# A change to a kernel

A Trainium2 kernel in Tile. Each change is traced through the code before it is run; then its result is given, and at the end why.

## The inputs

The reference program's inputs, by name, type and shape:

~~~text
x: float32 [16, 1024, 256]
adj: int32 [1024, 1024]
L0_gnn_W: float32 [256, 256]
L0_gnn_a: float32 [128]
L1_gnn_W: float32 [256, 256]
L1_gnn_a: float32 [512, 1]
L2_gnn_W: float32 [256, 256]
L2_gnn_a: float32 [4, 128]
L3_gnn_W: float32 [256, 256]
L3_gnn_a: float32 [512, 1]
~~~

## The kernel

This version passes the check below.

~~~python
import math
from contextlib import ExitStack
import concourse.bass as bass
import concourse.tile as tile
from concourse import mybir
from concourse._compat import with_exitstack
from concourse.masks import make_identity
F32 = mybir.dt.float32
BF16 = mybir.dt.bfloat16
I32 = mybir.dt.int32
U8 = mybir.dt.uint8
AF = mybir.ActivationFunctionType
ALU = mybir.AluOpType
AX = mybir.AxisListType
PSUM = bass.MemoryType.PSUM
P = 128
EPS = 1e-5
SHIFT = 60.0
EXP_SHIFT = math.exp(SHIFT)
STREAMS = 4
WBUFS = 19
PREPARATION = (0, 0, 1, 2, 3, 3, 4, 4, 5, 5, 5, 5, 6, 6, 7, 7, 8, 9)
LAYERS = [
    (4, 0.2, 0, 0),
    (1, 0.2, 0, 0),
    (4, 0.2, 128, 1),
    (1, 0.01, 0, 1),
]
@with_exitstack
def kernel_body(ctx: ExitStack, tc: tile.TileContext, x, adj, ws, avs, out):
    nc = tc.nc
    B, N, F = x.shape
    C = N // P
    K = F // P
    HALF = C // 2
    const = ctx.enter_context(tc.tile_pool(name="const", bufs=1))
    ident = const.tile([P, P], F32, name="ident")
    make_identity(nc, ident)
    neghalf = const.tile([P, C], F32, name="neghalf")
    nc.gpsimd.memset(neghalf, -0.5)
    half1 = const.tile([P, 1], F32, name="half1")
    nc.gpsimd.memset(half1, 0.5)
    ones = const.tile([P, P], F32, name="ones")
    nc.gpsimd.memset(ones, 1.0)
    masks = [const.tile([P, C, N], U8, name=f"mask{i}") for i in range(2)]
    wx = []
    for l, (H, _, _, _) in enumerate(LAYERS):
        wx.append(const.tile([P, K, F + 2 * H], F32, name=f"wx{l}"))
    nbias = [const.tile([P, 1], F32, name=f"nbias{l}") for l in range(len(LAYERS))]
    rbias = [const.tile([P, 1], F32, name=f"rbias{l}") for l in range(len(LAYERS))]
    with tc.tile_pool(name="wprep", bufs=2) as wp, tc.tile_pool(
        name="wpsum", bufs=2, space=PSUM
    ) as wps:
        for l, (H, slope, hs, _) in enumerate(LAYERS):
            D = F // H
            nc.sync.dma_start(out=wx[l][:, :, 0:F], in_=ws[l].rearrange("(k p) f -> p k f", p=P))
            a_bc = wp.tile([P, 2, H, D], F32, name="a_bc")
            for part in range(2):
                nc.scalar.dma_start(
                    out=a_bc[:, part],
                    in_=bass.AP(tensor=avs[l].tensor, offset=avs[l].offset + part * D,
                                ap=[[0, P], [hs, H], [1, D]]),
                )
            for k in range(K):
                for part in range(2):
                    prod = wp.tile([P, H, D], F32, name="prod")
                    nc.vector.tensor_mul(
                        prod, wx[l][:, k, 0:F].rearrange("p (h d) -> p h d", h=H), a_bc[:, part])
                    nc.vector.tensor_reduce(
                        wx[l][:, k, F + part * H:F + (part + 1) * H], prod, AX.X, ALU.add)
            sq = wp.tile([P, K, H], F32, name="sq")
            wd = wx[l][:, :, F + H:F + 2 * H]
            nc.vector.tensor_tensor(sq, wd, wd, op=ALU.mult)
            pn = wps.tile([P, H], F32, name="pn")
            for k in range(K):
                nc.tensor.matmul(pn, lhsT=ones, rhs=sq[:, k, :], start=(k == 0),
                                 stop=(k == K - 1))
            bound = wp.tile([P, 1], F32, name="bound")
            nc.vector.tensor_reduce(bound, pn, AX.X, ALU.max)
            nc.gpsimd.tensor_tensor(bound, bound, half1, op=ALU.pow)
            nc.vector.tensor_scalar(nbias[l], bound, -16.01 * slope, None, op0=ALU.mult)
            nc.vector.tensor_scalar(rbias[l], bound, -16.01 * (1.0 - slope), SHIFT,
                                    op0=ALU.mult, op1=ALU.add)
    with tc.tile_pool(name="mprep", bufs=2) as mp, tc.tile_pool(
        name="mpsum", bufs=2, space=PSUM
    ) as mps:
        identb = mp.tile([P, P], BF16, name="identb", bufs=1)
        nc.vector.tensor_copy(identb, ident)
        for ic in range(C):
            a_raw = mp.tile([P, N], I32, name="a_raw")
            nc.sync.dma_start(out=a_raw, in_=adj[ic * P:(ic + 1) * P, :])
            sgn = mp.tile([P, N], BF16, name="sgn")
            nc.vector.tensor_scalar(sgn, a_raw, -1.0, 1.0, op0=ALU.max, op1=ALU.min)
            pm = mps.tile([P, C, P], BF16, name="pm")
            for jc in range(C):
                nc.tensor.transpose(pm[:, jc, :], sgn[:, jc * P:(jc + 1) * P], identb)
            for m, op in ((0, ALU.is_gt), (1, ALU.not_equal)):
                nc.vector.tensor_scalar(masks[m][:, :, ic * P:(ic + 1) * P], pm, 0.0, None, op0=op)
    xpool = ctx.enter_context(tc.tile_pool(name="xpool", bufs=STREAMS))
    prep = ctx.enter_context(tc.tile_pool(name="prep", bufs=2))
    small = ctx.enter_context(tc.tile_pool(name="small", bufs=4))
    work = ctx.enter_context(tc.tile_pool(name="work", bufs=2))
    ps_g = ctx.enter_context(tc.tile_pool(name="ps_g", bufs=2, space=PSUM))
    ps_acc = ctx.enter_context(tc.tile_pool(name="ps_acc", bufs=2, space=PSUM))
    dram = ctx.enter_context(tc.tile_pool(name="dram", bufs=4, space=bass.MemoryType.DRAM))
    ps_p = ctx.enter_context(tc.tile_pool(name="ps_p", bufs=2, space=PSUM))
    L = len(LAYERS)
    steps = order_of_steps(B, L)
    xs = {}
    state = [dict() for _ in steps]
    def load(b):
        xs[b] = xpool.tile([P, C, F], F32, name="x")
        nc.sync.dma_start(out=xs[b], in_=x[b].rearrange("(c p) f -> p c f", p=P))
    def preparation(n):
        b, l = steps[n]
        H, slope, _, _ = LAYERS[l]
        D = F // H
        st = state[n]
        def stats(half):
            if half == 0:
                st["mv"] = small.tile([P, C, 2], F32, name="mv")
                st["bn"] = small.tile([P, C, 6], F32, name="bn")
            for c in range(half * HALF, (half + 1) * HALF):
                nc.vector.bn_stats(st["bn"][:, c, :], xs[b][:, c, :])
                nc.vector.bn_aggr(st["mv"][:, c, :], st["bn"][:, c, :])
            if half == 1:
                rstd = st["rstd"] = small.tile([P, C], F32, name="rstd")
                nc.gpsimd.tensor_scalar(rstd, st["mv"][:, :, 1], EPS, None, op0=ALU.add)
                nc.gpsimd.tensor_tensor(rstd, rstd, neghalf, op=ALU.pow)
                shift = st["shift"] = small.tile([P, C], F32, name="shift")
                nc.gpsimd.tensor_tensor(shift, st["mv"][:, :, 0], rstd, op=ALU.mult)
                nc.gpsimd.tensor_scalar(shift, shift, -1.0, None, op0=ALU.mult)
        def normalise(half):
            xn = st["xn", half] = prep.tile([P, HALF, F], F32, name="t4", bufs=3)
            for q in range(HALF):
                c = half * HALF + q
                nc.scalar.activation(xn[:, q, :], xs[b][:, c, :], AF.Identity,
                                     bias=st["shift"][:, c:c + 1], scale=st["rstd"][:, c:c + 1])
        def transpose(half, k):
            if k == 0:
                st["hT", half] = prep.tile([P, K, HALF * P], F32, name="hT")
            pt = ps_p.tile([P, HALF, P], F32, name="pp")
            for q in range(HALF):
                nc.tensor.transpose(pt[:, q, :], st["xn", half][:, q, k * P:(k + 1) * P], ident)
            nc.scalar.activation(st["hT", half][:, k, :], pt.rearrange("p q i -> p (q i)"),
                                 AF.Relu)
        def project(c):
            if c == 0:
                st["whx"] = prep.tile([P, C, H, D + 1], F32, name="whx", bufs=3)
                st["sd"] = small.tile([P, C, 2 * H], F32, name="sd")
            whx = st["whx"]
            half, q = divmod(c, HALF)
            pw = ps_p.tile([P, F + 2 * H], F32, name="pp")
            for k in range(K):
                nc.tensor.matmul(pw, lhsT=st["hT", half][:, k, q * P:(q + 1) * P],
                                 rhs=wx[l][:, k, :], start=(k == 0), stop=(k == K - 1))
            nc.scalar.activation(whx[:, c, :, D], pw[:, F + H:F + 2 * H], AF.Exp, bias=nbias[l],
                                 scale=slope)
            nc.scalar.activation(st["sd"][:, c, :], pw[:, F:F + 2 * H], AF.Copy)
            if H == 1:
                nc.scalar.activation(whx[:, c, 0, 0:D], pw[:, 0:D], AF.Copy,
                                     scale=whx[:, c, 0, D:D + 1])
            else:
                nc.scalar.activation(whx[:, c, :, 0:D],
                                     pw[:, 0:F].rearrange("p (h d) -> p h d", h=H), AF.Copy)
                nc.gpsimd.tensor_tensor(whx[:, c, :, 0:D], whx[:, c, :, 0:D],
                                        whx[:, c, :, D:D + 1].to_broadcast([P, H, D]),
                                        op=ALU.mult)
        def factors():
            sd = st["sd"]
            rcol = st["rcol"] = small.tile([P, C, H], F32, name="rcol")
            nc.scalar.activation(rcol, sd[:, :, H:2 * H], AF.Exp, bias=rbias[l],
                                 scale=1.0 - slope)
            gcol = st["gcol"] = small.tile([P, C, H], F32, name="gcol")
            nc.scalar.activation(gcol, sd[:, :, 0:H], AF.Exp, bias=rbias[l],
                                 scale=-(1.0 - slope))
            nc.gpsimd.tensor_scalar(gcol, gcol, EXP_SHIFT, None, op0=ALU.min)
        def rows():
            pt = ps_p.tile([C * H, P], F32, name="pp")
            nc.tensor.transpose(pt, st["gcol"].rearrange("p c h -> p (c h)"), ident)
            gT = small.tile([C * H, P], F32, name="gT", bufs=2)
            nc.scalar.activation(gT, pt, AF.Copy)
            st["grow"] = dram.tile([H, C, P], F32, name="grow")
            nc.sync.dma_start(out=st["grow"].rearrange("h c i -> c h i"), in_=gT)
        out = [lambda: stats(0), lambda: stats(1), lambda: normalise(0), lambda: normalise(1)]
        for half in range(2):
            out += [lambda half=half, k=k: transpose(half, k) for k in range(K)]
            out += [lambda c=c: project(c) for c in range(half * HALF, (half + 1) * HALF)]
        return list(zip(PREPARATION, out + [factors, rows], strict=True))
    def fetch(n, h):
        gs = state[n]["gs", h] = work.tile([P, N], F32, name="gs", bufs=2)
        nc.sync.dma_start(out=gs, in_=state[n]["grow"][h].rearrange("c i -> (c i)")
                          .partition_broadcast(P))
    def broadcast(n, h):
        g = state[n]["g", h] = ps_g.tile([P, N], F32, name="g")
        nc.scalar.activation(g, state[n]["gs", h], AF.Copy)
    def weights(n, h, jc):
        w = state[n]["w", h, jc] = work.tile([P, N], F32, name="w", bufs=WBUFS)
        nc.vector.scalar_tensor_tensor(w, state[n]["g", h], state[n]["rcol"][:, jc, h:h + 1],
                                       masks[LAYERS[steps[n][1]][3]][:, jc, :],
                                       op0=ALU.max, op1=ALU.mult)
    def aggregate(n, h, i0, per):
        H = LAYERS[steps[n][1]][0]
        D = F // H
        st = state[n]
        if h == 0 and i0 == 0:
            st["y"] = work.tile([P, C, H, D + 1], F32, name="y")
        acc = ps_acc.tile([P, per, D + 1], F32, name="acc")
        cols = P // 2 if H > 1 else P
        for q in range(per):
            for jc in range(C):
                for o in range((i0 + q) * P, (i0 + q + 1) * P, cols):
                    nc.tensor.matmul(acc[o % P:o % P + cols, q, :],
                                     lhsT=st["w", h, jc][:, o:o + cols],
                                     rhs=st["whx"][:, jc, h, :], start=(jc == 0),
                                     stop=(jc == C - 1))
        nc.scalar.activation(st["y"][:, i0:i0 + per, h, :], acc, AF.Copy)
    def finish(n):
        b, l = steps[n]
        H = LAYERS[l][0]
        D = F // H
        st = state[n]
        def views(half):
            s = slice(half * HALF, (half + 1) * HALF)
            return (xs[b][:, s, :].rearrange("p c (h d) -> p (c h) d", h=H),
                    st["y"][:, s, :, 0:D].rearrange("p c h d -> p (c h) d"),
                    st["r"][:, s, :].rearrange("p c h -> p (c h)"))
        def divide():
            st["r"] = small.tile([P, C, H], F32, name="r")
            nc.vector.reciprocal(st["r"], st["y"][:, :, :, D])
        def scaled(half):
            xh, yh, r = views(half)
            nc.gpsimd.tensor_tensor(yh, yh, r[:, :, None].to_broadcast([P, HALF * H, D]),
                                    op=ALU.mult)
            if l < L - 1:
                e = st["e", half] = prep.tile([P, HALF * H, D], F32, name="t4", bufs=3)
                nc.gpsimd.tensor_scalar(e, yh, 0.0, -3.0e38, op0=ALU.min, op1=ALU.max)
        def exponential(half):
            if l < L - 1:
                nc.scalar.activation(st["e", half], st["e", half], AF.Exp)
        def add(half):
            xh, yh, r = views(half)
            if l < L - 1:
                e = st["e", half]
                nc.vector.scalar_tensor_tensor(e, e, -1.0, yh, op0=ALU.add, op1=ALU.max)
                nc.gpsimd.tensor_add(xh, xh, e)
                return
            nc.vector.scalar_tensor_tensor(xh, yh, 0.0, xh, op0=ALU.max, op1=ALU.add)
            nc.sync.dma_start(
                out=out[b, half * HALF * P:(half + 1) * HALF * P, :].rearrange(
                    "(c p) f -> p c f", p=P), in_=xs[b][:, half * HALF:(half + 1) * HALF, :])
            if half == 1 and b + STREAMS < B:
                load(b + STREAMS)
        return [(0, divide), (0, lambda: scaled(0)), (1, lambda: scaled(1)),
                (1, lambda: exponential(0)), (2, lambda: exponential(1)),
                (2, lambda: add(0)), (3, lambda: add(1))]
    def groups(n):
        if LAYERS[steps[n][1]][0] == 1:
            return [(0, i, 1) for i in range(C)]
        return [(h, i, HALF) for h in range(LAYERS[steps[n][1]][0]) for i in (0, HALF)]
    tiles = [(n, h, jc) for n, (b, l) in enumerate(steps) for h in range(LAYERS[l][0])
             for jc in range(C)]
    place = {t: i for i, t in enumerate(tiles)}
    done = {"tiles": 0, "g": 0, "gs": 0, "free": 0, "prepared": 0, "wanted": 0}
    agenda = []
    def prepare(upto):
        while agenda and (agenda[0][0] <= upto or agenda[0][1] < done["wanted"]):
            _, n, piece, last = agenda.pop(0)
            piece()
            if last:
                done["prepared"] = n + 1
                fetch_heads()
    def plan(n, at):
        new = preparation(n)
        agenda.extend((at + k, n, piece, i == len(new) - 1) for i, (k, piece) in enumerate(new))
        agenda.sort(key=lambda a: a[:2])
    def fetch_heads():
        while done["gs"] < min(done["g"] + 2 * C, len(tiles)):
            n, h, _ = tiles[done["gs"]]
            if n >= done["prepared"]:
                break
            fetch(n, h)
            done["gs"] += C
    def emit_tiles(upto, must=False):
        while done["tiles"] < min(upto, len(tiles)):
            i = done["tiles"]
            while done["g"] <= min(i + C // 2, len(tiles) - 1):
                n, h, _ = tiles[done["g"]]
                if n >= done["prepared"]:
                    if i < done["g"] or not must:
                        break
                    done["wanted"] = n + 1
                    prepare(-1)
                broadcast(n, h)
                done["g"] += C
                fetch_heads()
            if i >= done["g"]:
                return
            weights(*tiles[i])
            done["tiles"] += 1
    for b in range(STREAMS):
        load(b)
    ready_at = [-1] * len(steps)
    last = {}
    for n, (b, l) in enumerate(steps):
        ready_at[n] = last.get(b % STREAMS, -9)
        last[b % STREAMS] = n
    for n in range(2):
        plan(n, -99)
        prepare(0)
    ending = []
    with tc.manual_schedule():
        for n in range(len(steps)):
            for k, (h, i0, per) in enumerate(groups(n)):
                if n + 2 < len(steps) and k == (0 if ready_at[n + 2] < n - 1 else 4):
                    plan(n + 2, 8 * n + k)
                emit_tiles(place[n, h, C - 1] + 1, must=True)
                aggregate(n, h, i0, per)
                if i0 + per == C:
                    done["free"] = place[n, h, C - 1] + 1
                while ending and ending[0][0] <= k:
                    ending.pop(0)[1]()
                prepare(8 * n + k)
                ahead = 4 if per > 1 else 2
                emit_tiles(min(done["tiles"] + ahead, done["free"] + WBUFS))
            for _, piece in ending:
                piece()
            ending = finish(n)
        for _, piece in ending:
            piece()
def order_of_steps(B, L):
    depth = B // STREAMS * L
    one = [[(k // L * STREAMS + s, k % L) for k in range(depth)] for s in range(STREAMS)]
    at = [0] * STREAMS
    turns = [0, 1, 2, 0, 3, 2] + [0, 1, 2, 3] * depth
    steps = []
    for s in turns:
        if at[s] < depth:
            steps.append(one[s][at[s]])
            at[s] += 1
    return steps
_OUT = ((16, 1024, 256), "float32")
def kernel(**inputs):
    import numpy as np
    import concourse.bacc as bacc
    from concourse.bass_utils import run_bass_kernel_spmd
    nc = bacc.Bacc("TRN2", target_bir_lowering=False, num_devices=1)
    arrays, aps = {}, {}
    for name, a in inputs.items():
        a = np.ascontiguousarray(a)
        arrays[f"in_{name}"] = a
        aps[name] = nc.dram_tensor(f"in_{name}", a.shape, mybir.dt.from_np(a.dtype),
                                   kind="ExternalInput").ap()
    out = nc.dram_tensor("out_0", _OUT[0], mybir.dt.from_np(np.dtype(_OUT[1])),
                         kind="ExternalOutput").ap()
    with tile.TileContext(nc) as tc:
        kernel_body(tc, aps["x"], aps["adj"], [aps[f"L{l}_gnn_W"] for l in range(4)],
                         [aps[f"L{l}_gnn_a"] for l in range(4)], out)
    r = run_bass_kernel_spmd(nc, [arrays], core_ids=[0])
    return r.results[0]["out_0"]
~~~

## The check

Each version is built for the chip and then run in the instruction-level simulator with its race detector on. The run must end, and the outputs must be finite and agree with the reference within bounds. A version can fail by a data race, a semaphore race, a deadlock, NaN or inf, wrong values, a read of memory that it has not written, or a refusal by the build. The simulator fills memory that was never written with NaN and refuses most reads of bytes that still belong to an earlier tile. Tile gives a tile its slot at its first write; tiles of one tag take their slots in the order in which the code first writes them, while other ready work may be reordered; a deadlock over slots is found when the kernel is built.

## Change 1, to the kernel above

~~~diff
--- before.py
+++ after.py
@@ -18,8 +18,11 @@
 SHIFT = 60.0
 EXP_SHIFT = math.exp(SHIFT)
 STREAMS = 4
-WBUFS = 19
-PREPARATION = (0, 0, 1, 2, 3, 3, 4, 4, 5, 5, 5, 5, 6, 6, 7, 7, 8, 9)
+WBUFS = 17
+PREPARATION = {
+    1: (0, (0, 0, 2, 3, 4, 4, 5, 5, 6, 6, 6, 6, 7, 7, 8, 8, 9, 10, 10, 12)),
+    4: (-4, (0, 0, 2, 3, 4, 4, 7, 7, 7, 7, 7, 7, 9, 9, 9, 9, 10, 11, 11, 13)),
+}
 LAYERS = [
     (4, 0.2, 0, 0),
     (1, 0.2, 0, 0),
@@ -96,7 +99,7 @@
                 nc.tensor.transpose(pm[:, jc, :], sgn[:, jc * P:(jc + 1) * P], identb)
             for m, op in ((0, ALU.is_gt), (1, ALU.not_equal)):
                 nc.vector.tensor_scalar(masks[m][:, :, ic * P:(ic + 1) * P], pm, 0.0, None, op0=op)
-    xpool = ctx.enter_context(tc.tile_pool(name="xpool", bufs=STREAMS))
+    xpool = ctx.enter_context(tc.tile_pool(name="xpool", bufs=STREAMS + 1))
     prep = ctx.enter_context(tc.tile_pool(name="prep", bufs=2))
     small = ctx.enter_context(tc.tile_pool(name="small", bufs=4))
     work = ctx.enter_context(tc.tile_pool(name="work", bufs=2))
@@ -109,7 +112,6 @@
     xs = {}
     state = [dict() for _ in steps]
     def load(b):
-        xs[b] = xpool.tile([P, C, F], F32, name="x")
         nc.sync.dma_start(out=xs[b], in_=x[b].rearrange("(c p) f -> p c f", p=P))
     def preparation(n):
         b, l = steps[n]
@@ -131,7 +133,7 @@
                 nc.gpsimd.tensor_tensor(shift, st["mv"][:, :, 0], rstd, op=ALU.mult)
                 nc.gpsimd.tensor_scalar(shift, shift, -1.0, None, op0=ALU.mult)
         def normalise(half):
-            xn = st["xn", half] = prep.tile([P, HALF, F], F32, name="t4", bufs=3)
+            xn = st["xn", half] = prep.tile([P, HALF, F], F32, name="xn")
             for q in range(HALF):
                 c = half * HALF + q
                 nc.scalar.activation(xn[:, q, :], xs[b][:, c, :], AF.Identity,
@@ -186,19 +188,31 @@
         for half in range(2):
             out += [lambda half=half, k=k: transpose(half, k) for k in range(K)]
             out += [lambda c=c: project(c) for c in range(half * HALF, (half + 1) * HALF)]
-        return list(zip(PREPARATION, out + [factors, rows], strict=True))
+        begin, at = PREPARATION[H]
+        begin = max(begin + 8 * (n - 2), ready[n]) if n > 1 else -99
+        return [(begin + k, piece) for k, piece in
+                zip(at, out + [factors, rows, lambda: fetch_heads(n + 1), lambda: None],
+                    strict=True)]
     def fetch(n, h):
-        gs = state[n]["gs", h] = work.tile([P, N], F32, name="gs", bufs=2)
+        gs = state[n]["gs", h] = work.tile([P, N], F32, name="gs", bufs=1)
         nc.sync.dma_start(out=gs, in_=state[n]["grow"][h].rearrange("c i -> (c i)")
                           .partition_broadcast(P))
     def broadcast(n, h):
         g = state[n]["g", h] = ps_g.tile([P, N], F32, name="g")
         nc.scalar.activation(g, state[n]["gs", h], AF.Copy)
-    def weights(n, h, jc):
-        w = state[n]["w", h, jc] = work.tile([P, N], F32, name="w", bufs=WBUFS)
-        nc.vector.scalar_tensor_tensor(w, state[n]["g", h], state[n]["rcol"][:, jc, h:h + 1],
-                                       masks[LAYERS[steps[n][1]][3]][:, jc, :],
-                                       op0=ALU.max, op1=ALU.mult)
+    def weights(n, h, t):
+        H, _, _, mask = LAYERS[steps[n][1]]
+        st = state[n]
+        w = work.tile([P, N], F32, name="w", bufs=WBUFS)
+        if H > 1:
+            parts = [(t, 0, N)]
+        else:
+            parts = [(t % HALF * 2 + i, t // HALF * (N // 2), N // 2) for i in range(2)]
+        for i, (jc, o, size) in enumerate(parts):
+            st["w", h, jc, o] = w[:, i * size:(i + 1) * size]
+            nc.vector.scalar_tensor_tensor(
+                st["w", h, jc, o], st["g", h][:, o:o + size], st["rcol"][:, jc, h:h + 1],
+                masks[mask][:, jc, o:o + size], op0=ALU.max, op1=ALU.mult)
     def aggregate(n, h, i0, per):
         H = LAYERS[steps[n][1]][0]
         D = F // H
@@ -207,11 +221,12 @@
             st["y"] = work.tile([P, C, H, D + 1], F32, name="y")
         acc = ps_acc.tile([P, per, D + 1], F32, name="acc")
         cols = P // 2 if H > 1 else P
+        origin = 0 if H > 1 else i0 // HALF * (N // 2)
         for q in range(per):
             for jc in range(C):
                 for o in range((i0 + q) * P, (i0 + q + 1) * P, cols):
                     nc.tensor.matmul(acc[o % P:o % P + cols, q, :],
-                                     lhsT=st["w", h, jc][:, o:o + cols],
+                                     lhsT=st["w", h, jc, origin][:, o - origin:o - origin + cols],
                                      rhs=st["whx"][:, jc, h, :], start=(jc == 0),
                                      stop=(jc == C - 1))
         nc.scalar.activation(st["y"][:, i0:i0 + per, h, :], acc, AF.Copy)
@@ -233,7 +248,7 @@
             nc.gpsimd.tensor_tensor(yh, yh, r[:, :, None].to_broadcast([P, HALF * H, D]),
                                     op=ALU.mult)
             if l < L - 1:
-                e = st["e", half] = prep.tile([P, HALF * H, D], F32, name="t4", bufs=3)
+                e = st["e", half] = prep.tile([P, HALF * H, D], F32, name="e")
                 nc.gpsimd.tensor_scalar(e, yh, 0.0, -3.0e38, op0=ALU.min, op1=ALU.max)
         def exponential(half):
             if l < L - 1:
@@ -246,38 +261,42 @@
                 nc.gpsimd.tensor_add(xh, xh, e)
                 return
             nc.vector.scalar_tensor_tensor(xh, yh, 0.0, xh, op0=ALU.max, op1=ALU.add)
+        def store(half):
             nc.sync.dma_start(
                 out=out[b, half * HALF * P:(half + 1) * HALF * P, :].rearrange(
                     "(c p) f -> p c f", p=P), in_=xs[b][:, half * HALF:(half + 1) * HALF, :])
-            if half == 1 and b + STREAMS < B:
-                load(b + STREAMS)
+            after = by_last.index(b) + STREAMS + 1
+            if half == 1 and after < B:
+                allocate(after)
+                load(by_last[after])
         return [(0, divide), (0, lambda: scaled(0)), (1, lambda: scaled(1)),
                 (1, lambda: exponential(0)), (2, lambda: exponential(1)),
-                (2, lambda: add(0)), (3, lambda: add(1))]
+                (2, lambda: add(0)), (3, lambda: add(1))] + (
+                    [(4, lambda: store(0)), (5, lambda: store(1))] if l == L - 1 else [])
     def groups(n):
         if LAYERS[steps[n][1]][0] == 1:
             return [(0, i, 1) for i in range(C)]
         return [(h, i, HALF) for h in range(LAYERS[steps[n][1]][0]) for i in (0, HALF)]
-    tiles = [(n, h, jc) for n, (b, l) in enumerate(steps) for h in range(LAYERS[l][0])
-             for jc in range(C)]
+    tiles = [(n, h, t) for n, (b, l) in enumerate(steps) for h in range(LAYERS[l][0])
+             for t in range(C)]
     place = {t: i for i, t in enumerate(tiles)}
-    done = {"tiles": 0, "g": 0, "gs": 0, "free": 0, "prepared": 0, "wanted": 0}
+    done = {"tiles": 0, "g": 0, "gs": 0, "rows": 0, "free": 0, "prepared": 0}
     agenda = []
     def prepare(upto):
-        while agenda and (agenda[0][0] <= upto or agenda[0][1] < done["wanted"]):
+        while agenda and agenda[0][0] <= upto:
             _, n, piece, last = agenda.pop(0)
             piece()
             if last:
                 done["prepared"] = n + 1
-                fetch_heads()
-    def plan(n, at):
+    def plan(n):
         new = preparation(n)
-        agenda.extend((at + k, n, piece, i == len(new) - 1) for i, (k, piece) in enumerate(new))
+        agenda.extend((at, n, piece, i == len(new) - 1) for i, (at, piece) in enumerate(new))
         agenda.sort(key=lambda a: a[:2])
-    def fetch_heads():
-        while done["gs"] < min(done["g"] + 2 * C, len(tiles)):
+    def fetch_heads(below=0):
+        done["rows"] = max(done["rows"], below)
+        while done["gs"] < min(done["g"] + C, len(tiles)):
             n, h, _ = tiles[done["gs"]]
-            if n >= done["prepared"]:
+            if n >= done["rows"]:
                 break
             fetch(n, h)
             done["gs"] += C
@@ -289,8 +308,7 @@
                 if n >= done["prepared"]:
                     if i < done["g"] or not must:
                         break
-                    done["wanted"] = n + 1
-                    prepare(-1)
+                    prepare(max(a[0] for a in agenda if a[1] == n))
                 broadcast(n, h)
                 done["g"] += C
                 fetch_heads()
@@ -298,26 +316,39 @@
                 return
             weights(*tiles[i])
             done["tiles"] += 1
+    first, last, ready = {}, {}, [0] * len(steps)
+    for n, (b, l) in enumerate(steps):
+        first.setdefault(b, n)
+        ready[n] = 8 * (last[b] + 1) + 4 if b in last else -99
+        last[b] = n
+    by_last = sorted(range(B), key=last.get)
+    def allocate(i):
+        xs[by_last[i]] = xpool.tile([P, C, F], F32, name="x")
+    for i in range(STREAMS + 1):
+        allocate(i)
     for b in range(STREAMS):
         load(b)
-    ready_at = [-1] * len(steps)
-    last = {}
-    for n, (b, l) in enumerate(steps):
-        ready_at[n] = last.get(b % STREAMS, -9)
-        last[b % STREAMS] = n
-    for n in range(2):
-        plan(n, -99)
-        prepare(0)
+    planned = 0
+    def plan_up_to(now):
+        nonlocal planned
+        while planned < len(steps) and max(ready[planned], 8 * (planned - 2) - 4) <= now:
+            plan(planned)
+            planned += 1
     ending = []
     with tc.manual_schedule():
+        for planned in (1, 2):
+            plan(planned - 1)
+            prepare(-1)
         for n in range(len(steps)):
+            if n == 1:
+                load(by_last[STREAMS])
             for k, (h, i0, per) in enumerate(groups(n)):
-                if n + 2 < len(steps) and k == (0 if ready_at[n + 2] < n - 1 else 4):
-                    plan(n + 2, 8 * n + k)
-                emit_tiles(place[n, h, C - 1] + 1, must=True)
+                plan_up_to(8 * n + k)
+                half = LAYERS[steps[n][1]][0] == 1
+                emit_tiles(place[n, h, HALF - 1 if half and i0 < HALF else C - 1] + 1, must=True)
                 aggregate(n, h, i0, per)
-                if i0 + per == C:
-                    done["free"] = place[n, h, C - 1] + 1
+                if i0 + per == C or (half and i0 + per == HALF):
+                    done["free"] = place[n, h, C - 1 if i0 + per == C else HALF - 1] + 1
                 while ending and ending[0][0] <= k:
                     ending.pop(0)[1]()
                 prepare(8 * n + k)
~~~

### Trace

1. Hunks, in order.
   - `WBUFS` goes from 19 to 17. `PREPARATION` becomes two 20-entry tables keyed by H, each with a start offset.
   - `xpool` gets 5 slots. `load` no longer calls `tile()`; `allocate` does.
   - Tag `t4` (3 slots) splits into `xn` (2 slots) and `e` (2 slots).
   - `preparation` returns absolute positions and adds a `fetch_heads` piece and an empty piece.
   - `gs` drops from 2 slots to 1.
   - `weights` packs two half rows per `w` tile when H is 1; `aggregate` indexes by `origin`.
   - `store` is separated from `add` and allocates the next batch by `by_last`.
   - `ready`, `plan_up_to` and `allocate` replace `ready_at`; the first two preparations move inside `manual_schedule`.

2. SBUF, bytes per partition (B=16, N=1024, F=256, C=8, K=2, HALF=4).
   - const: 512+32+32+512+16384+8384+256 = 26112.
   - x: 5*8192 = 40960. xn: 8192. e: 8192. hT: 8192. whx: 3*8320 = 24960.
   - small: 4*960+1024 = 4864. gs: 4096. w: 17*4096 = 69632. y: 16640.
   - The sum is 211840, against about 208 KiB usable by the Trainium skill's SBUF page. The old sum was also 211840. Space closes.

3. Table lengths. The pieces are 2 stats, 2 normalise, 2*(2 transposes + 4 projects), factors, rows, fetch and an empty piece, which is 20. Both tuples have 20 entries, so `strict=True` holds.

4. Batch allocation. The steps begin (0,0), (1,0), (2,0), (0,1), (3,0), (2,1), then rounds of four streams.
   - The last steps of batches 0, 2, 1, 3, 4, 6 are 10, 12, 15, 17, 26, 28, so `by_last` starts 0, 2, 1, 3, 4, 6, 5, 7.
   - The first five allocations cover batches 0 to 4, so `load(b)` for 0..3 finds its names, and `load(by_last[STREAMS])` is batch 4.
   - Batch 0's store runs in step 11 at k=5 and loads batch 6. That batch is first prepared for step 16, at 8*14-4 = 108, which is step 13 k=4.
   - Batch 5 is loaded in step 13 and wanted from 132; batch 7 in step 16 and wanted from 148. The last batch, 15, follows batch 9. Names exist before use.

5. Packed weights. For H=1, tile t<4 holds jc 2t and 2t+1 for columns 0..511; t≥4 holds columns 512..1023.
   - For i0=0 `origin` is 0; for i0=7 it is 512 and the slice is 384..511, inside the 512-wide part.
   - At i0<4 only `place[n, h, HALF - 1]` is required, which covers all eight jc of that half. Keys for H=4 are always (h, jc, 0).
   - `done["free"]` advances at i0=3 and i0=7, after the reading matmuls. Early tiles stop at `done["free"] + WBUFS`; a required head needs at most 8 past free. The `w` slots close.

6. `gs` with one slot. `fetch_heads` fetches only while `gs < g + C`, so the next fetch follows the broadcast that reads the former tile. Every `rows` piece is followed by a fetch piece, so each broadcast has its source.

7. Does a preparation read x too early? `add(1)` runs at k=3 of the following step, and `ready` is `8 * (last[b] + 1) + 4`. Endings are popped before `prepare`. The forced call in step 6 goes up to 49 and reaches no unplanned piece; step 63 is planned at 500 and forced at 504. `max(...)` therefore never sees an empty sequence. This closes.

8. Question: do two `xn` slots suffice when preparations overlap?
   - Ordinary spacing, H=1 then H=4, differs by 4: the next `normalise(0)` is at +6, after the first half's transposes at +4; `normalise(1)` is at +7, after +6.
   - H=4 then H=1 also reaches a difference of 4 (steps 6 and 7 begin at 36 and 40): step 7 normalises at 42 and 43; step 6 transposes at 40 and at 43, with n=6 sorted first. It just fits.

9. Early steps 3 and 4. Step 3 is (0,1), H=1: `begin = max(0 + 8*1, ready[3])`, with ready[3] = 8*(0+1)+4 = 12, so 12. Step 4 is (3,0), H=4: max(-4+16, -99) = 12. Both begin at 12.
   - `plan_up_to(12)` admits step 3 (max(12, 4)) and step 4 (max(-99, 12)) in the same call.
   - Step 2 finished preparing at -4+13 = 9, so nothing forces a different order.
   - Sorted by `(at, n)`: position 14 runs normalise(0) of step 3, then of step 4. Position 15 runs normalise(1) of step 3, then of step 4. Position 16 holds the first transposes of either.

10. Slots along that order. Position 14 fills both `xn` slots. The third first write, step 3's `normalise(1)`, needs a release, but the only readers of the two live tiles are the transposes at 16, later in the code. The old code began these steps at 12 and 16 with three `t4` slots, so this order is new.

11. Could engines running apart break the wait? Suppose TensorE reaches step 3's transposes of half 0. They fill both `pp` slots and free one `xn` slot, so step 3's `normalise(1)` proceeds.
    - Step 4's `normalise(1)` then needs step 4's first `xn`, which its transposes at 16 must read.
    - Those need a `pp` slot, which only the `AF.Relu` activation of step 3 gives back. That Relu is on ScalarE at position 16, behind step 4's `normalise(1)` at 15.
    - The Trainium skill's PSUM page calls the ScalarE queue strict FIFO, so with code order kept the cycle is normalise, transpose, `pp`, Relu, normalise.

12. Is that order kept? The region is under `tc.manual_schedule()`, whose body is not printed. If ready Relus may overtake a blocked normalise there, the cycle dissolves. The code's bookkeeping of `done["free"] + WBUFS` fits an order that is kept.

13. Remaining tags. `e` is written at k=0 and 1 and last read at k=2 and 3. `hT` of steps 3 and 4: step 3's second tile at 18 follows its projects at 17 and 18; step 4's at 19 follows its own. `whx` of step 4 at 19 needs step 1 ended, which is at 15. `y` alternates two slots. All close.

14. Weighing. Space, names, x updates and packed weights close. One fault stands: the third and fourth `xn` tiles of steps 3 and 4 are written before either of the first two is read, with two slots. Under the written order this is a slot cycle that the build should find; the doubt is how freely the manual schedule may reorder. The forecast is a deadlock.

Verdict before the run: it deadlocks (chance of passing: 30 in 100).

### Result

The version deadlocked.

~~~text
DeadlockException: Deadlock detected!
Tile gs_2063 (needed by I-2064, InstDMACopy from kernel.py::198) is waiting for a slot of tag 'gs' (without tag= or offset=, a tile's tag is its name) of pool 'work' (bufs=1); all of that tag's slots are held by gs_1891.
Tile pp_2159 (needed by I-2160, InstMatmult from kernel.py::146) is waiting for a slot of tag 'pp' (without tag= or offset=, a tile's tag is its name) of pool 'ps_p' (bufs=2); all of that tag's slots are held by pp_2146, pp_2152.
Tile xn_2056 (needed by I-2057, InstActivation from kernel.py::139) is waiting for a slot of tag 'xn' (without tag= or offset=, a tile's tag is its name) of pool 'prep' (bufs=2); all of that tag's slots are held by xn_1972, xn_2051.
If the tiles on a line above must be live at the same time, raise bufs= for their tag or give some of them another tag.
  line 387, in kernel: with tile.TileContext(nc) as tc:
~~~

## Trying a fix

Step 11 found this fault. Step 3 holds `xn_2051` and both `pp` tiles; step 4 holds `xn_1972`, whose transposes need `pp_2159`, while its `xn_2056` blocks ScalarE. The `gs_2063` wait follows. Both begin at 12; a repair can space adjacent preparations, since a third slot exceeds SBUF while the other slot counts stay.

~~~diff
--- before.py
+++ after.py
@@ -317,8 +317,8 @@
             weights(*tiles[i])
             done["tiles"] += 1
-    first, last, ready = {}, {}, [0] * len(steps)
+    first, last, ready = {}, {}, [-99] * len(steps)
     for n, (b, l) in enumerate(steps):
         first.setdefault(b, n)
-        ready[n] = 8 * (last[b] + 1) + 4 if b in last else -99
+        ready[n] = max(8 * (last[b] + 1) + 4 if b in last else -99, ready[n - 1] + 4)
         last[b] = n
     by_last = sorted(range(B), key=last.get)
~~~

Step 4 now begins at 16, so its `xn` writes at 18 and 19 follow step 3's transposes at 16 and 18. Every adjacent pair is at least 4 apart, other begins stay put, and step 4 finishes at 29, before 32. Slot counts and SBUF space are unchanged. The later `xn`, `hT`, `whx` and `gs` waits all point backwards in code order. What remains is a fault that the build's deadlock hid, such as a race. Chance of passing: 88 in 100.

The patched version passed the check.

The pass confirms that the spacing removes the cycle and that nothing else stopped the check; the patched version was not run on a chip. The patch cures the fault, giving up only the equal start of steps 3 and 4. "Every adjacent pair is at least 4 apart" is false for steps 0 and 1: both begin at -99, and they are safe because each is prepared whole in turn. No other place needs mending.

## Why change 1 failed

A slot wait is safe when the last use it waits for can be reached without the blocked write. Here that use needs a `pp` slot, whose `AF.Relu` stands on ScalarE behind the blocked `normalise(1)`. The Trainium skill's PSUM page gives ScalarE a strict FIFO. Before the change, begins of 12 and 16 and three `t4` slots protected these lines.

On a chip. The build stops while the instructions are being ordered, so no program exists and nothing reaches a chip.

The trace in hindsight. Steps 9 to 11 decided it, and they hold: the message shows their cycle, with step 3's second `xn` already placed, as step 11 supposed. Step 12 rested on the unprinted body of `manual_schedule`; the result settles that no ready Relu overtook the blocked normalise. The byte sum 211840, the 20-entry tables, the batch order and the positions 36, 40 and 49 recount correctly. Step 6 closed `gs` in code order; the patched version keeps its one slot and passes, which fits a `gs` wait that only followed from the blocked ScalarE work.

To carry over. When a change moves the start positions of software-pipelined pieces or cuts a tag's slots, list the positions of the steps whose spacing is irregular and check which overlap, then follow each slot's release through the in-order engine that must perform it.
